# A change to a kernel

A Trainium2 kernel in Tile for eight cores. Each change is traced through the code before it is run; then its result is given, and at the end why.

## The inputs

From the reference program:

~~~python
kernel_name = 'mk_adj_resnorm_d2_adj_r2_dde396'
_drawn_inputs = setup_float32
def setup_float32(seed: int=0):
    np.random.seed(seed)
    _w = jnp.asarray
    def _rec_inputs():
        import jax
        import jax.numpy as jnp
        _gk = jax.random.key(0)
        x = -0.0005207 + 1.001 * jax.random.normal(jax.random.fold_in(_gk, 1), (8192, 128), jnp.float32)
        _a = jax.random.bernoulli(jax.random.fold_in(_gk, 2), 0.000488281, (8192, 8192))
        _a = jnp.logical_or(_a, jnp.eye(8192, dtype=bool))
        _af = _a.astype(jnp.float32)
        _af = _af * jax.random.uniform(jax.random.fold_in(_gk, 3), (8192, 8192), jnp.float32, 0.05, 1)
        adj = _af
        return (x, adj)
    x, adj = _rec_inputs()
    def _L0_gnn_setup():
        import jax, jax.numpy as jnp
        import numpy as np
        ALPHA = 0.1
        N, F = (8192, 128)
        key = jax.random.key(0)
        k1, k2, k3 = jax.random.split(key, 3)
        x = jax.random.normal(k1, (N, F), dtype=jnp.float32)
        adj = jax.random.uniform(k2, (N, N), dtype=jnp.float32)
        h = jax.random.normal(k3, (N, F), dtype=jnp.float32)
        return {'x': x, 'adj': adj, 'h': h}
    _L0_gnn_all = _L0_gnn_setup()
    _L0_gnn_in = {k: v for k, v in _L0_gnn_all.items() if k in ('h',)}
    del _L0_gnn_all
    def _L1_gnn_setup():
        import jax, jax.numpy as jnp
        import numpy as np
        N, IN_DIM, OUT_DIM = (4096, 128, 128)
        key = jax.random.key(0)
        k1, k2, k3, k4 = jax.random.split(key, 4)
        X = jax.random.normal(k1, (N, IN_DIM), dtype=jnp.float32)
        A = jax.random.uniform(k2, (N, N), dtype=jnp.float32)
        bound = 1.0 / np.sqrt(IN_DIM)
        W = jax.random.uniform(k3, (OUT_DIM, IN_DIM), minval=-bound, maxval=bound, dtype=jnp.float32)
        b = jax.random.uniform(k4, (OUT_DIM,), minval=-bound, maxval=bound, dtype=jnp.float32)
        return {'X': X, 'A': A, 'W': W, 'b': b}
    _L1_gnn_all = _L1_gnn_setup()
    _L1_gnn_in = {k: v for k, v in _L1_gnn_all.items() if k in ('W', 'b')}
    del _L1_gnn_all
    return {'x': x, 'adj': adj, 'L0_gnn_h': _L0_gnn_in['h'], 'L1_gnn_W': _L1_gnn_in['W'], 'L1_gnn_b': _L1_gnn_in['b']}
def setup_float32(seed=0):
    import zlib
    import numpy as np
    out = dict(_drawn_inputs(seed))
    spreads = {}
    factors = {}
    for name, (base, spread) in spreads.items():
        noise = np.random.default_rng([zlib.crc32(name.encode()), seed]).standard_normal(out[name].shape)
        drawn = base * np.exp(spread * noise) if base else spread * noise
        out[name] = jnp.asarray(drawn.astype(out[name].dtype))
    for name, factor in factors.items():
        out[name] = (out[name] * factor).astype(out[name].dtype)
    return out
def setup_inputs():
    return {k: jnp.asarray(v).astype(jnp.bfloat16) for k, v in setup_float32(0).items()}
~~~

## The kernel

This version passes the check below.

~~~python
import concourse.bass as bass
from concourse import mybir
from concourse.masks import make_identity
BF = mybir.dt.bfloat16
F32 = mybir.dt.float32
ACT = mybir.ActivationFunctionType
ALU = mybir.AluOpType
ENG = mybir.EngineType
NG = 8
XP = 130
def input_shard_spec():
    rows = (("core_a", "core_b", "hbm"), None)
    return {"adj": rows, "L0_gnn_h": rows}
def kernel(tc, ins, outs):
    nc = tc.nc
    x, adj, h = ins["x"], ins["adj"], ins["L0_gnn_h"]
    W, b = ins["L1_gnn_W"], ins["L1_gnn_b"]
    out = outs[0]
    pid = nc.gpsimd.partition_id()
    groups = [list(range(8))]
    with (
        tc.sbuf_pool(name="big", bufs=1) as big,
        tc.sbuf_pool(name="stage", bufs=5) as stp,
        tc.sbuf_pool(name="xst", bufs=3) as xst,
        tc.sbuf_pool(name="small", bufs=2) as sm,
        tc.psum_pool(name="ps1", bufs=2) as ps1,
        tc.psum_pool(name="pst", bufs=1) as pst,
        tc.psum_pool(name="ps2", bufs=1) as ps2,
    ):
        adjT = [[big.tile([128, 16, 4, 32, 2], BF, name=f"adjT{g}_{hf}") for hf in range(2)] for g in range(NG)]
        xa = big.tile([128, 8, 8, XP], BF, name="xa", tag="u")
        hs = big.tile([128, 8, 128], BF, name="hs")
        res = [big.tile([128, 128], F32, name=f"res{g}") for g in range(NG)]
        zsend = [big.tile([128, 128], BF, name=f"zs{g}") for g in range(NG)]
        zall = [big.tile([128, 8, 128], BF, name=f"zall{g}") for g in range(NG)]
        ofin = [big.tile([128, 128], BF, name=f"ofin{g}") for g in range(NG)]
        dinv = big.tile([128, NG], F32, name="dinv")
        ident = big.tile([128, 128], BF, name="ident")
        wT = big.tile([128, 128], BF, name="wT")
        bb = big.tile([128, 128], BF, name="bb")
        epsb = big.tile([128, 1], F32, name="epsb")
        oneb = big.tile([128, 1], F32, name="oneb")
        av = adj.rearrange("(t q g) (c a l) -> g t a q c l", t=4, q=32, g=8, c=8, a=4)
        xv = x.rearrange("(c P r) f -> c P r f", c=8, P=128)
        nc.vector.memset(xa[:, :, :, 128:129], 1.0)
        nc.vector.memset(epsb[:], 1e-5)
        nc.vector.memset(oneb[:], 1.0)
        for c in range(8):
            xs = xst.tile([128, 8, 128], BF, name="xs")
            nc.gpsimd.dma_start(out=xs[:], in_=xv[c])
            nc.scalar.copy(xa[:, c, :, 0:128], xs[:])
        nc.scalar.dma_start(out=hs[:], in_=h.rearrange("(P r) f -> P r f", P=128))
        make_identity(nc, ident[:])
        nc.gpsimd.dma_start(out=bb[:], in_=b[:].partition_broadcast(128))
        wsb = sm.tile([128, 128], BF, name="wsb")
        nc.gpsimd.dma_start(out=wsb[:], in_=W[:, :])
        nc.gpsimd.tensor_scalar(hs[:], hs[:], 0.1, 0.0, op0=ALU.mult, op1=ALU.add)
        pacc = [ps2.tile([128, 2, 128], F32, name=f"pacc{k}") for k in range(4)]
        def load(g):
            for t in range(4):
                st = stp.tile([128, 8, 256], BF, name="st")
                for a in range(4):
                    eng = nc.scalar if a == 3 or (a == 2 and t % 2 == 1) else nc.sync
                    eng.dma_start(out=st[32 * a : 32 * a + 32], in_=av[g, t, a])
                w = st[:].rearrange("P c l -> P (c l)").bitcast(F32).rearrange("P (c p b) -> P c b p", c=8, b=4)
                for hf in range(2):
                    d = adjT[g][hf][:].rearrange("P k t q o -> P (k t q o)").bitcast(F32)
                    d = d.rearrange("P (c b t q) -> P t c b q", c=4, b=4, t=4)
                    nc.vector.transpose(d[:, t], w[:, 4 * hf : 4 * hf + 4])
        def blk(g, c, r):
            return adjT[g][c // 4][:, (c % 4) * 4 + r // 2, :, :, r % 2].rearrange("P t q -> P (t q)")
        def pass1(g):
            p1 = ps1.tile([128, 132], F32, name="p1")
            for c in range(8):
                for r in range(8):
                    nc.tensor.matmul(p1[:, 0:129], blk(g, c, r), xa[:, c, r, 0:129],
                                     start=(c == 0 and r == 0), stop=(c == 7 and r == 7))
            return p1
        def ln1(g, p1):
            xh = sm.tile([128, 128], F32, name="xh")
            nc.gpsimd.tensor_tensor(
                xh[:], xa[:, bass.ds(pid, 1), g, 0:128].rearrange("P o f -> P (o f)"), hs[:, g, :], op=ALU.add)
            t1 = sm.tile([128, 128], F32, name="t1")
            nc.vector.scalar_tensor_tensor(t1[:], p1[:, 0:128], 0.9, xh[:], op0=ALU.mult, op1=ALU.add)
            sd = sm.tile([128, 2], F32, name="sd")
            st6 = sm.tile([128, 6], F32, name="st6")
            mv = sm.tile([128, 2], F32, name="mv")
            nc.scalar.activation(sd[:, 1:2], p1[:, 128:129], ACT.Sqrt, bias=oneb[:])
            nc.vector.bn_stats(st6[:], t1[:])
            nc.vector.bn_aggr(mv[:], st6[:])
            nc.scalar.activation(sd[:, 0:1], mv[:, 1:2], ACT.Sqrt, bias=epsb[:])
            rs = sm.tile([128, 2], F32, name="rs")
            nc.vector.reciprocal(rs[:], sd[:])
            y = sm.tile([128, 128], F32, name="y")
            nc.vector.tensor_scalar(y[:], t1[:], mv[:, 0:1], rs[:, 0:1], op0=ALU.subtract, op1=ALU.mult)
            z = sm.tile([128, 128], BF, name="z")
            nc.vector.tensor_scalar(z[:], y[:], rs[:, 1:2], None, op0=ALU.mult)
            nc.gpsimd.tensor_copy(dinv[:, g : g + 1], rs[:, 1:2])
            nc.gpsimd.tensor_tensor(res[g][:], y[:], bb[:], op=ALU.add)
            return z
        def zmm(g, z):
            pT = pst.tile([128, 128], BF, name="pT")
            nc.tensor.transpose(pT[:], z[:], ident[:])
            zT = sm.tile([128, 128], BF, name="zT")
            nc.scalar.copy(zT[:], pT[:])
            pz = pst.tile([128, 128], F32, name="pz")
            nc.tensor.matmul(pz[:], zT[:], wT[:], start=True, stop=True)
            nc.scalar.copy(zsend[g][:], pz[:])
            nc.vector.scalar_tensor_tensor(res[g][:], pz[:], dinv[:, g : g + 1], res[g][:], op0=ALU.mult, op1=ALU.add)
        def chunk(i, j, first, last):
            acc = pacc[i % 4][:, i // 4, :]
            for r in range(8):
                nc.tensor.matmul(acc, blk(i, r, j), zall[j][:, r, :],
                                 start=(first and r == 0 and i < 4), stop=(last and r == 7), skip_group_check=True)
        def fin(i):
            acc = pacc[i % 4][:, i // 4, :]
            t2 = sm.tile([128, 128], F32, name="t2")
            nc.vector.scalar_tensor_tensor(t2[:], acc, dinv[:, i : i + 1], res[i][:], op0=ALU.mult, op1=ALU.add)
            st6 = sm.tile([128, 6], F32, name="st6b")
            mv = sm.tile([128, 2], F32, name="mvb")
            nc.vector.bn_stats(st6[:], t2[:])
            nc.vector.bn_aggr(mv[:], st6[:])
            s2 = sm.tile([128, 1], F32, name="s2")
            nc.scalar.activation(s2[:], mv[:, 1:2], ACT.Sqrt, bias=epsb[:])
            r2 = sm.tile([128, 1], F32, name="r2")
            nc.vector.reciprocal(r2[:], s2[:])
            nc.vector.tensor_scalar(ofin[i][:], t2[:], mv[:, 0:1], r2[:], op0=ALU.subtract, op1=ALU.mult)
        done = set()
        cnt = [0] * NG
        def emit(i, j):
            done.add((i, j))
            cnt[i] += 1
            chunk(i, j, cnt[i] == 1, cnt[i] == NG)
        def fill(g, n):
            cand = [(i, j) for j in range(g) for i in range(g + 1) if (i, j) not in done]
            for i, j in cand[:n]:
                emit(i, j)
        order_pe = tc.manual_schedule(engines={ENG.PE})
        with order_pe:
            pw = pst.tile([128, 128], BF, name="pT")
            nc.tensor.transpose(pw[:], wsb[:], ident[:])
            nc.scalar.copy(wT[:], pw[:])
            with tc.collective(replica_groups=groups, shared_outs=[z[:] for z in zall], sems=NG) as cx:
                for g in range(NG):
                    load(g)
                    p1 = pass1(g)
                    z = ln1(g, p1)
                    fill(g, 5)
                    zmm(g, z)
                    inc = cx.remote_dma_broadcast_einops(
                        zall[g][:], zsend[g][:], remote_sem=cx.sems[g], repeat="R p f -> S p R f")
                    cx.wait_inc(cx.sems[g], inc, acquire=[zall[g][:]])
            oall = big.tile([128, NG, 8, 128], BF, name="oall", tag="u")
            with tc.collective(replica_groups=groups, shared_outs=[oall[:]], sems=NG) as cx:
                for i in range(NG):
                    for j in range(NG - 1):
                        if (i, j) not in done:
                            emit(i, j)
                    if i >= 3:
                        for k in range(i + 1):
                            if (k, NG - 1) not in done and cnt[k] == NG - 1:
                                emit(k, NG - 1)
                                fin(k)
                                inc = cx.remote_dma_broadcast_einops(
                                    oall[:, k], ofin[k][:], remote_sem=cx.sems[k], repeat="R p f -> S p R f")
                                cx.wait_inc(cx.sems[k], inc, acquire=[oall[:, k]])
                                nc.sync.dma_start(
                                    out=out.rearrange("(R P g) f -> g P R f", R=8, P=128)[k], in_=oall[:, k])
~~~

## The check

Each version is built for the chip and then run in the instruction-level simulator with its race detector on. The run must end, and the outputs must be finite and agree with the reference within bounds. A version can fail by a data race, a semaphore race, a deadlock, NaN or inf, wrong values, a read of memory that it has not written, or a refusal by the build. The simulator fills memory that was never written with NaN and refuses most reads of bytes that still belong to an earlier tile. Tile gives a tile its slot at its first write; tiles of one tag take their slots in the order in which the code first writes them, while other ready work may be reordered; a deadlock over slots is found when the kernel is built. The race detector takes semaphore waits and drains, with what follows from them, as order. Queue order serves between TensorE's matmuls and transposes, except in the row-tile case below; on another engine it does not order a compute instruction's write after an earlier compute instruction's read, whatever the distance. It also counts as data races, when nothing orders them, two engines on one PSUM bank and 32-partition quadrant, reads included; two matmuls from different row tiles of one tiling mode into one bank and quadrant; and two Pool instructions in which different Q7 cores both read or both write the same 16 partitions, the cores being counted from each operand's start partition. A wait on an engine's compute instruction covers its earlier compute instructions. Most reads of SBUF or PSUM bytes last written under another tensor's name are refused, padding included.

## Change 1, to the kernel above

~~~diff
--- before.py
+++ after.py
@@ -16,72 +16,80 @@
     x, adj, h = ins["x"], ins["adj"], ins["L0_gnn_h"]
     W, b = ins["L1_gnn_W"], ins["L1_gnn_b"]
     out = outs[0]
-    pid = nc.gpsimd.partition_id()
+    pid = nc.sync.partition_id()
     groups = [list(range(8))]
     with (
         tc.sbuf_pool(name="big", bufs=1) as big,
-        tc.sbuf_pool(name="stage", bufs=5) as stp,
-        tc.sbuf_pool(name="xst", bufs=3) as xst,
+        tc.sbuf_pool(name="stage", bufs=3) as stp,
+        tc.sbuf_pool(name="xst", bufs=2) as xst,
         tc.sbuf_pool(name="small", bufs=2) as sm,
         tc.psum_pool(name="ps1", bufs=2) as ps1,
         tc.psum_pool(name="pst", bufs=1) as pst,
         tc.psum_pool(name="ps2", bufs=1) as ps2,
     ):
-        adjT = [[big.tile([128, 16, 4, 32, 2], BF, name=f"adjT{g}_{hf}") for hf in range(2)] for g in range(NG)]
-        xa = big.tile([128, 8, 8, XP], BF, name="xa", tag="u")
-        hs = big.tile([128, 8, 128], BF, name="hs")
+        adjT = [big.tile([128, 32, 4, 32, 2], BF, name=f"adjT{g}") for g in range(NG)]
+        xa = big.tile([128, 64, XP], BF, name="xa", tag="u")
+        xo = big.tile([128, NG, 128], BF, name="xo")
+        ho = big.tile([128, NG, 128], BF, name="ho")
         res = [big.tile([128, 128], F32, name=f"res{g}") for g in range(NG)]
         zsend = [big.tile([128, 128], BF, name=f"zs{g}") for g in range(NG)]
         zall = [big.tile([128, 8, 128], BF, name=f"zall{g}") for g in range(NG)]
-        ofin = [big.tile([128, 128], BF, name=f"ofin{g}") for g in range(NG)]
+        ofin = [big.tile([128, 2, 128], BF, name=f"ofin{k}") for k in range(NG // 2)]
         dinv = big.tile([128, NG], F32, name="dinv")
         ident = big.tile([128, 128], BF, name="ident")
+        perm = big.tile([128, 128], BF, name="perm")
         wT = big.tile([128, 128], BF, name="wT")
         bb = big.tile([128, 128], BF, name="bb")
         epsb = big.tile([128, 1], F32, name="epsb")
         oneb = big.tile([128, 1], F32, name="oneb")
-        av = adj.rearrange("(t q g) (c a l) -> g t a q c l", t=4, q=32, g=8, c=8, a=4)
-        xv = x.rearrange("(c P r) f -> c P r f", c=8, P=128)
-        nc.vector.memset(xa[:, :, :, 128:129], 1.0)
+        av = adj.rearrange("(q t g) (a l) -> g a q t l", t=4, q=32, g=8, a=4)
+        xv = x.rearrange("(P s) f -> P s f", P=128)
+        nc.vector.memset(xa[:, :, 128:129], 1.0)
         nc.vector.memset(epsb[:], 1e-5)
         nc.vector.memset(oneb[:], 1.0)
         for c in range(8):
             xs = xst.tile([128, 8, 128], BF, name="xs")
-            nc.gpsimd.dma_start(out=xs[:], in_=xv[c])
-            nc.scalar.copy(xa[:, c, :, 0:128], xs[:])
-        nc.scalar.dma_start(out=hs[:], in_=h.rearrange("(P r) f -> P r f", P=128))
+            nc.gpsimd.dma_start(out=xs[:], in_=xv[:, 8 * c : 8 * c + 8])
+            nc.scalar.copy(xa[:, 8 * c : 8 * c + 8, 0:128], xs[:])
         make_identity(nc, ident[:])
         nc.gpsimd.dma_start(out=bb[:], in_=b[:].partition_broadcast(128))
         wsb = sm.tile([128, 128], BF, name="wsb")
         nc.gpsimd.dma_start(out=wsb[:], in_=W[:, :])
-        nc.gpsimd.tensor_scalar(hs[:], hs[:], 0.1, 0.0, op0=ALU.mult, op1=ALU.add)
+        nc.gpsimd.tensor_copy(
+            perm[:].rearrange("P (t p hh) -> P p hh t", t=4, hh=2),
+            ident[:].rearrange("P (p hh t) -> P p hh t", t=4, hh=2),
+        )
         pacc = [ps2.tile([128, 2, 128], F32, name=f"pacc{k}") for k in range(4)]
-        def load(g):
+        def load(g, tp):
+            st = stp.tile([128, 2, 2048], BF, name="st")
+            for a in range(4):
+                nc.sync.dma_start(out=st[32 * a : 32 * a + 32], in_=av[g, a][:, 2 * tp : 2 * tp + 2])
+            return st
+        def flip(g, tp, st):
+            w = st[:].rearrange("P t l -> P (t l)").bitcast(F32).rearrange("P (t p k) -> P t k p", t=2, k=32)
+            d = adjT[g][:].rearrange("P k t q o -> P (k t q o)").bitcast(F32).rearrange("P (k t q) -> P t k q", t=4, q=32)
+            for hf in range(2):
+                nc.vector.transpose(d[:, 2 * tp : 2 * tp + 2, 16 * hf : 16 * hf + 16], w[:, :, 16 * hf : 16 * hf + 16])
+        def blk(g, s):
+            return adjT[g][:, s // 2, :, :, s % 2].rearrange("P t q -> P (t q)")
+        def own_rows():
             for t in range(4):
-                st = stp.tile([128, 8, 256], BF, name="st")
-                for a in range(4):
-                    eng = nc.scalar if a == 3 or (a == 2 and t % 2 == 1) else nc.sync
-                    eng.dma_start(out=st[32 * a : 32 * a + 32], in_=av[g, t, a])
-                w = st[:].rearrange("P c l -> P (c l)").bitcast(F32).rearrange("P (c p b) -> P c b p", c=8, b=4)
-                for hf in range(2):
-                    d = adjT[g][hf][:].rearrange("P k t q o -> P (k t q o)").bitcast(F32)
-                    d = d.rearrange("P (c b t q) -> P t c b q", c=4, b=4, t=4)
-                    nc.vector.transpose(d[:, t], w[:, 4 * hf : 4 * hf + 4])
-        def blk(g, c, r):
-            return adjT[g][c // 4][:, (c % 4) * 4 + r // 2, :, :, r % 2].rearrange("P t q -> P (t q)")
+                nc.sync.dma_start(
+                    out=xo[32 * t : 32 * t + 32],
+                    in_=x[bass.ds(pid * 1024, 1024), :].rearrange("(q t g) f -> t q g f", t=4, g=8)[t])
+                nc.sync.dma_start(
+                    out=ho[32 * t : 32 * t + 32], in_=h.rearrange("(q t g) f -> t q g f", t=4, g=8)[t])
+            for g in range(NG):
+                nc.gpsimd.tensor_scalar(res[g][:], ho[:, g], 0.1, 0.0, op0=ALU.mult, op1=ALU.add)
+                nc.gpsimd.tensor_tensor(res[g][:], res[g][:], xo[:, g], op=ALU.add)
         def pass1(g):
             p1 = ps1.tile([128, 132], F32, name="p1")
-            for c in range(8):
-                for r in range(8):
-                    nc.tensor.matmul(p1[:, 0:129], blk(g, c, r), xa[:, c, r, 0:129],
-                                     start=(c == 0 and r == 0), stop=(c == 7 and r == 7))
+            for s in range(64):
+                nc.tensor.matmul(p1[:, 0:129], blk(g, s), xa[:, s, 0:129], start=(s == 0), stop=(s == 63))
             return p1
         def ln1(g, p1):
-            xh = sm.tile([128, 128], F32, name="xh")
-            nc.gpsimd.tensor_tensor(
-                xh[:], xa[:, bass.ds(pid, 1), g, 0:128].rearrange("P o f -> P (o f)"), hs[:, g, :], op=ALU.add)
             t1 = sm.tile([128, 128], F32, name="t1")
-            nc.vector.scalar_tensor_tensor(t1[:], p1[:, 0:128], 0.9, xh[:], op0=ALU.mult, op1=ALU.add)
+            nc.vector.scalar_tensor_tensor(t1[:], p1[:, 0:128], 0.9, res[g][:], op0=ALU.mult, op1=ALU.add)
             sd = sm.tile([128, 2], F32, name="sd")
             st6 = sm.tile([128, 6], F32, name="st6")
             mv = sm.tile([128, 2], F32, name="mv")
@@ -94,7 +102,7 @@
             y = sm.tile([128, 128], F32, name="y")
             nc.vector.tensor_scalar(y[:], t1[:], mv[:, 0:1], rs[:, 0:1], op0=ALU.subtract, op1=ALU.mult)
             z = sm.tile([128, 128], BF, name="z")
-            nc.vector.tensor_scalar(z[:], y[:], rs[:, 1:2], None, op0=ALU.mult)
+            nc.scalar.activation(z[:], y[:], ACT.Copy, scale=rs[:, 1:2])
             nc.gpsimd.tensor_copy(dinv[:, g : g + 1], rs[:, 1:2])
             nc.gpsimd.tensor_tensor(res[g][:], y[:], bb[:], op=ALU.add)
             return z
@@ -102,16 +110,22 @@
             pT = pst.tile([128, 128], BF, name="pT")
             nc.tensor.transpose(pT[:], z[:], ident[:])
             zT = sm.tile([128, 128], BF, name="zT")
-            nc.scalar.copy(zT[:], pT[:])
+            nc.scalar.copy(zT[:].rearrange("P (p hh t) -> P t p hh", t=4, hh=2),
+                           pT[:].rearrange("P (t p hh) -> P t p hh", t=4, hh=2))
             pz = pst.tile([128, 128], F32, name="pz")
             nc.tensor.matmul(pz[:], zT[:], wT[:], start=True, stop=True)
             nc.scalar.copy(zsend[g][:], pz[:])
-            nc.vector.scalar_tensor_tensor(res[g][:], pz[:], dinv[:, g : g + 1], res[g][:], op0=ALU.mult, op1=ALU.add)
-        def chunk(i, j, first, last):
+        cnt = [0] * NG
+        done = set()
+        def emit(i, j):
             acc = pacc[i % 4][:, i // 4, :]
-            for r in range(8):
-                nc.tensor.matmul(acc, blk(i, r, j), zall[j][:, r, :],
-                                 start=(first and r == 0 and i < 4), stop=(last and r == 7), skip_group_check=True)
+            if cnt[i] == 0:
+                nc.tensor.matmul(acc, perm[:], zsend[i][:], start=(i < 4), stop=False, skip_group_check=True)
+            done.add((i, j))
+            cnt[i] += 1
+            for u in range(8):
+                nc.tensor.matmul(acc, blk(i, 8 * u + j), zall[j][:, u, :],
+                                 start=False, stop=(cnt[i] == NG and u == 7), skip_group_check=True)
         def fin(i):
             acc = pacc[i % 4][:, i // 4, :]
             t2 = sm.tile([128, 128], F32, name="t2")
@@ -124,34 +138,37 @@
             nc.scalar.activation(s2[:], mv[:, 1:2], ACT.Sqrt, bias=epsb[:])
             r2 = sm.tile([128, 1], F32, name="r2")
             nc.vector.reciprocal(r2[:], s2[:])
-            nc.vector.tensor_scalar(ofin[i][:], t2[:], mv[:, 0:1], r2[:], op0=ALU.subtract, op1=ALU.mult)
-        done = set()
-        cnt = [0] * NG
-        def emit(i, j):
-            done.add((i, j))
-            cnt[i] += 1
-            chunk(i, j, cnt[i] == 1, cnt[i] == NG)
+            nc.vector.tensor_scalar(ofin[i // 2][:, i % 2], t2[:], mv[:, 0:1], r2[:], op0=ALU.subtract, op1=ALU.mult)
         def fill(g, n):
             cand = [(i, j) for j in range(g) for i in range(g + 1) if (i, j) not in done]
             for i, j in cand[:n]:
                 emit(i, j)
-        order_pe = tc.manual_schedule(engines={ENG.PE})
-        with order_pe:
+        with tc.manual_schedule(engines={ENG.PE, ENG.DVE, ENG.SP}):
             pw = pst.tile([128, 128], BF, name="pT")
             nc.tensor.transpose(pw[:], wsb[:], ident[:])
             nc.scalar.copy(wT[:], pw[:])
             with tc.collective(replica_groups=groups, shared_outs=[z[:] for z in zall], sems=NG) as cx:
+                for tp in range(2):
+                    flip(0, tp, load(0, tp))
+                own_rows()
                 for g in range(NG):
-                    load(g)
                     p1 = pass1(g)
+                    if g + 1 < NG:
+                        flip(g + 1, 0, load(g + 1, 0))
+                        st = load(g + 1, 1)
+                        if g >= 3:
+                            flip(g + 1, 1, st)
                     z = ln1(g, p1)
+                    if g + 1 < NG and g < 3:
+                        flip(g + 1, 1, st)
                     fill(g, 5)
                     zmm(g, z)
                     inc = cx.remote_dma_broadcast_einops(
-                        zall[g][:], zsend[g][:], remote_sem=cx.sems[g], repeat="R p f -> S p R f")
+                        zall[g][:], zsend[g][:], remote_sem=cx.sems[g], repeat="R (p u) f -> S (R p) u f", sizes={"u": 8})
                     cx.wait_inc(cx.sems[g], inc, acquire=[zall[g][:]])
-            oall = big.tile([128, NG, 8, 128], BF, name="oall", tag="u")
-            with tc.collective(replica_groups=groups, shared_outs=[oall[:]], sems=NG) as cx:
+            oall = big.tile([128, NG // 2, 8, 2, 128], BF, name="oall", tag="u")
+            ov = out.rearrange("(R q t k g) f -> k t q R (g f)", R=8, t=4, k=4, g=2)
+            with tc.collective(replica_groups=groups, shared_outs=[oall[:]], sems=NG // 2) as cx:
                 for i in range(NG):
                     for j in range(NG - 1):
                         if (i, j) not in done:
@@ -161,8 +178,11 @@
                             if (k, NG - 1) not in done and cnt[k] == NG - 1:
                                 emit(k, NG - 1)
                                 fin(k)
-                                inc = cx.remote_dma_broadcast_einops(
-                                    oall[:, k], ofin[k][:], remote_sem=cx.sems[k], repeat="R p f -> S p R f")
-                                cx.wait_inc(cx.sems[k], inc, acquire=[oall[:, k]])
-                                nc.sync.dma_start(
-                                    out=out.rearrange("(R P g) f -> g P R f", R=8, P=128)[k], in_=oall[:, k])
+                                if k % 2 == 1:
+                                    e = k // 2
+                                    inc = cx.remote_dma_broadcast_einops(
+                                        oall[:, e], ofin[e][:], remote_sem=cx.sems[e], repeat="R p g f -> S p R g f")
+                                    cx.wait_inc(cx.sems[e], inc, acquire=[oall[:, e]])
+                                    for t in range(4):
+                                        nc.sync.dma_start(
+                                            out=ov[e, t], in_=oall[32 * t : 32 * t + 32, e].rearrange("q R g f -> q R (g f)"))
~~~

### Trace

1. Hunks, in order.
 - `pid` moves from `nc.gpsimd` to `nc.sync`.
 - `stage` goes from 5 to 3 bufs with `st` now 8192 B; `xst` goes from 3 to 2 bufs.
 - `adjT` becomes one tile per g of 16384 B. `xa` becomes [128, 64, XP]. `hs` goes; `xo`, `ho` and `perm` are new. `ofin` becomes four pair tiles.
 - `av` and `xv` are re-indexed. `load` is split into `load` and `flip`; `blk` is indexed by s; `own_rows` fills `res`.
 - `ln1` reads `res[g]`; `z` moves to ScalarE.
 - `zmm` permutes columns into `zT` and drops the update of `res` from `pz`.
 - `emit` absorbs `chunk` and gains a first matmul of `perm` and `zsend[i]` into `pacc`.
 - PE, DVE and SP are scheduled manually. The z broadcast pattern and the output broadcasts change; the second collective has 4 semaphores.

2. Space. The `big` pool: `adjT` 131072, `xa`/`oall` 16640, `xo` and `ho` 4096, `res` 4096, `zsend` 2048, `zall` 16384, `ofin` 2048, four 256 B tiles 1024, and `dinv`, `epsb`, `oneb` 96 at 32 B each. That is 177504. `stage` adds 24576 and `xst` 4096, giving 206176. The `small` tags come to about 2560, doubled 5120: 211296. The Trainium skill puts usable SBUF at about 208 KiB, which is 212992, so about 1.7 KB remains if tiles are padded to 32 B. Any scratch inside `make_identity` is not printed. PSUM is 2 + 2 + 4 = 8 banks.

3. Does the transposed adjacency still match `xa`? `st` partition 32a+q holds row 32q+8t+g, columns 2048a+l. The word index is 32p+k, so after 32x32 transposes `adjT[g][32a+p, k, t, q, o]` holds column 2048a+64p+2k+o = 64(32a+p)+s with s = 2k+o. `xv` is "(P s) f" with 64 values of s, so `xa[P, s]` is the same column. In `blk`, t strides 64 elements and q strides 2, so (t q) merges into 128 columns. Each `flip` call writes t of 2·tp and 2·tp+1 and both k halves; two calls fill the tile.

4. Own rows. `xo[32t+q, g]` comes from x row 1024·pid+32q+8t+g, which is the row of `p1` at partition 32t+q. `ho` matches from the shard. `pid` belongs to sync and only a sync DMA uses it. `res[g]` is written by both Pool instructions, in code order before `ln1(0)`. The later `res[g]` write takes `y`, which follows `t1`'s read. This agrees with the old `xh`.

5. Order of z. `pT` column 32t+2p+hh goes to `zT` column 8p+4hh+t = 4q+t, since q = 2p+hh. `zsend[g]` partition m = 4q+t is therefore row 8m+g. The broadcast puts m = 8p+u at partition 16R+p, slot u. The global row is 1024R+64p+8u+g = 64(16R+p)+8u+g, so s = 8u+j in `emit` is right. The source splits partitions as (p u); the Trainium skill warns of non-leading dims that step partitions, but the same stream can be taken as 128 plain source partitions, and the helper's lowering is not printed. This stays open, and not a finding.

6. `perm`: column 32t+2p+hh takes `ident` column 8p+4hh+t, so `perm.T @ zsend[i]` gives at partition 32t+q row 4q+t. That is the self term formerly added through `pz`, later multiplied by `dinv` in `fin`. The algebra holds.

7. Flags. Is `start=(i < 4)` still issued before group i+4 in the shared bank? (0,0) is emitted at g=1, and (4,0) no earlier than g=4. Likewise 1, 2 and 3 precede 5, 6 and 7. The upper group finds its bits clear and its `perm` matmul overwrites, as the Trainium skill describes for disjoint columns. The zero region is no problem.

8. Who writes `zsend[i]` before `emit` reads it? The only writer is `nc.scalar.copy(zsend[g][:], pz[:])` in `zmm(g, z)`. The loop's order is `fill(g, 5)` and then `zmm(g, z)`.
 - g=0: `range(0)` gives no candidates; `zmm(0)` then writes `zsend[0]`.
 - g=1: j=0 and i in `range(2)` give (0,0) and (1,0), both within five. `emit(0, 0)` reads `zsend[0]`, written. `emit(1, 0)` has `cnt[1] == 0`, so it issues `matmul(acc, perm[:], zsend[1][:], ...)`. `zmm(1)` has not been called, so nothing has written `zsend[1]`.
 - g=2: candidates begin with (2,0), again reading `zsend[2]` before `zmm(2)`.

9. Could scheduling rescue step 8? Dependencies are taken in the order the code writes them: the read of `zsend[1]` comes first, so the later copy is a write after that read, not its producer. PE is also in `manual_schedule`, so that matmul precedes the transpose and matmul in `zmm(1)` on the PE queue, and `pz` for g=1 does not exist yet. Each `zs{g}` has its own name and one buffer, so no earlier tile supplies those bytes. Before the change, `chunk(g, j)` with i=g read only `blk` and `zall[j]` with j<g, which is why i=g was allowed in `cand`.

10. Remaining places. `ofin[e]` halves are written by `fin(2e)` and `fin(2e+1)` before the odd k sends; completion order has k=0,1,2,3 at i=3, then 4 to 7, so pairs are complete. `ov[e, t]` takes row 32q+8t+2e+g, matching `oall`'s partition 32t+q. `st` rotates three slots with at most two live per g, and each `flip` follows its `load`, so no slot cycle appears.

11. Weighing. Layout, permutation and accumulation flags hold. The fault is certain on every schedule: the (1,0) matmul reads `zsend[1]` before its only write, at g=1. It should be met as a read of never-written memory (or of a tile with no slot yet); NaN in `pacc` would be the consequence if it were let through. The forecast is failure by an unwritten read.

Verdict before the run: it reads memory that it has not written, or goes out of bounds (chance of passing: 3 in 100).

### Result

The version read memory that it had not written, or went out of bounds.

~~~text
concourse.bass_interp.WorkerFailure: Worker process crashed during simulation: 1 (exit code 1), 2 (exit code 1), 3 (exit code 1), 4 (exit code 1), 6 (exit code 1), 8 (exit code 1)
Worker 1 raised RuntimeError: Attempt to read data for sbuf tensor zs1_137 (id: 26) accessed memory that's uninitialized
(The other workers' errors are in this exception's `raised`, and on stderr.)
~~~

## Trying a fix

Step 8 found this fault. `zs1_137` in the message is `zsend[1]`: at g=1, `emit(1, 0)` issues its `perm` matmul before `zmm(1)`. The self term has to follow that write. Every group ends with j = `NG - 1`, after all eight `zmm` calls, so it fits there.

~~~diff
--- before.py
+++ after.py
@@ -120,11 +120,11 @@
         def emit(i, j):
             acc = pacc[i % 4][:, i // 4, :]
-            if cnt[i] == 0:
-                nc.tensor.matmul(acc, perm[:], zsend[i][:], start=(i < 4), stop=False, skip_group_check=True)
+            if cnt[i] == NG - 1:
+                nc.tensor.matmul(acc, perm[:], zsend[i][:], start=False, stop=False, skip_group_check=True)
             done.add((i, j))
             cnt[i] += 1
             for u in range(8):
                 nc.tensor.matmul(acc, blk(i, 8 * u + j), zall[j][:, u, :],
-                                 start=False, stop=(cnt[i] == NG and u == 7), skip_group_check=True)
+                                 start=(cnt[i] == 1 and u == 0 and i < 4), stop=(cnt[i] == NG and u == 7), skip_group_check=True)
         def fin(i):
             acc = pacc[i % 4][:, i // 4, :]
~~~

`fill` only takes j up to 6, so all reads of `zsend[i]` in `emit` now follow `zmm(7)`. The first chunk of groups 0 to 3 opens each bank before groups 4 to 7 write there, and the late self term adds onto set bits. No tile or space is added. The risk is a fault hidden until now: the lowering of the `(p u)` broadcast, the second collective or the paired output stores, none of which the failed run reached for certain. Chance of passing: 77 in 100.

The patched version passed the check.

The pass confirms that the self term no longer reads `zsend[i]` before its write and that the later parts, the paired stores included, hold in the simulator; the patched version was not run on a chip. The patch cures the fault: the same term is still added once per group. It gives up only the self term's place at the head of its group. The broadcast lines are untouched, and no other place needs mending. The try goes too far where it says that the failed run reached none of the later parts for certain. On the PE queue the matmuls of `emit(0, 0)` come before `emit(1, 0)`, and they read `zall[0]`, whose `acquire` makes them wait for the first `(p u)` broadcast. Worker 1 had therefore received that broadcast when it failed; only the values it delivered had not been checked.

## Why change 1 failed

The rule comes from the message: SBUF that nothing has written may not be read by a matmul. Tile takes the order in which the code writes a read and a write, so a write placed later is an overwrite that waits for the read, not its producer. Before the change `chunk` read only `blk` and `zall[j]` with j < g inside `fill`, so a visit to the group's own row was safe. A chip would be harmed (not run): whatever bytes lie there enter the group's sum in `pacc` through the `perm` matmul, and `fin` uses the sum.

The trace in hindsight. The forecast was right. Step 8 decided it, with the candidates at g=1 and the one writer of the buffer, and step 9 rightly rules out the scheduler. Step 7's order of groups within a bank also carries over to the patched version, where the first `blk` matmul takes over `start`.

Step 5 left the broadcast's lowering open as not printed. The failed run did not settle it, but the patched version keeps that line and passed. Step 2 left scratch in `make_identity` open; the build got past it.

To carry over. When a helper gains a read of a buffer, list the calls that carry out that read, here the first visit to each group, and check that the buffer has been written in code order before each of them.
